# A change to a kernel

A Trainium2 kernel in raw Bass for eight cores. Each change is traced through the code before it is run; then its result is given, and at the end why.

## The inputs

From the reference program:

~~~python
kernel_name = 'mk_adj_resnorm_d1_adj_r2_7f86a3'
~~~

The reference program's inputs, by name, type and shape, before any split over the cores:

~~~text
x: float32 [4096, 128]
adj: float32 [4096, 4096]
L0_gnn_gat_W: float32 [3, 128, 128]
L0_gnn_gat_a: float32 [3, 256, 1]
L0_gnn_edge_Wih: float32 [384, 128]
L0_gnn_edge_Whh: float32 [384, 128]
L0_gnn_edge_bih: float32 [384]
L0_gnn_edge_bhh: float32 [384]
L0_gnn_node_Wih: float32 [384, 128]
L0_gnn_node_Whh: float32 [384, 128]
L0_gnn_node_bih: float32 [384]
L0_gnn_node_bhh: float32 [384]
~~~

## The kernel

This version passes the check below. Parts that the changes do not touch are left out, as marked.

~~~python
import numpy as np
from contextlib import ExitStack
import concourse.bass as bass
import concourse.mybir as mybir
from concourse.alu_op_type import AluOpType as ALU
CORES = 8
P = 128
N = 4096
T = N // P
R = N // CORES
RT = R // P
HEADS = 3
G3 = 3 * P
ALPHA = 0.2
NEG_INF = -9.0e15
EPS = 1e-5
DC = 3
CC = 3
NC = DC + CC * RT
UT = DC + CC
GN = 10
GX = GN - RT
CLASSES = 1 + RT
FIRST = CLASSES
TABD = P + R
TABC = P + P
PIECES = 4
PB = T // PIECES
PJ = PB * P
HB = T // 2
RC = CLASSES * HB
QB = 8
QUARTERS = T // QB
PARTS = 3
EC = HEADS * PARTS
EK = EC + PARTS
ECN = EC + PARTS
BIG = 3.0e38
CPACK = 4 * P + 2 * RC + T + 5 + G3 + 2 * HEADS + 12 + T
RB = 5
MR = 4
SKIP = 2 * N
# ... lines 43 to 46 left out
ACT = mybir.ActivationFunctionType
AX = mybir.AxisListType
def build(nc, d, out):
    ctx = ExitStack()
    with ctx:
        def sb(name, shape, dt=fp32):
            return ctx.enter_context(nc.sbuf_tensor(name, shape, dt))
        def sem(name):
            return ctx.enter_context(nc.semaphore(name))
        e_dram = nc.dram_tensor("e_rows", (2 * HEADS, N), fp32, kind="Internal").ap()
# ... lines 57 to 59 left out
        def within(pack, first, size, parts=0):
            x = pack[:, first:first + size]
            return x.rearrange("p (a b) -> p a b", a=parts) if parts else x
# ... lines 63 to 66 left out
        WT = within(cpack, C0 + T + 5, G3, HEADS)
# ... lines 68 to 72 left out
        W = within(lpack, 0, G3, HEADS)
# ... lines 74 to 77 left out
        identb = sb("identb", [P, P], bf16)
# ... lines 79 to 87 left out
        XH = sb("XH", [P, 2, R])
# ... lines 89 to 113 left out
        BIASD = sb("BIASD", [P, DC, R], bf16)
        BIASC = sb("BIASC", [P, CC * RT, P], bf16)
# ... lines 116 to 148 left out
        def at(start, size):
            return arena[:, start:start + size]
        def at16(start, size):
            return arena[:, start:start + size // 2].bitcast(bf16)
# ... lines 153 to 157 left out
        EARLY = 5 * N + MR * (QB * P // 2)
# ... lines 159 to 164 left out
        TAB = 7 * N + N // 2
        tabd = at(TAB, DC * TABD).rearrange("p (c f) -> p c f", f=TABD)
        tabc = at(TAB + DC * TABD, RT * CC * TABC).rearrange("p (c f) -> p c f", f=TABC)
        SC = [at(2 * N + k * R, R) for k in range(6)]
        SE = [at(2 * N + (11 + k) * R, R) for k in (0, 1, 2, 3, 0, 0)]
        gsum, yc, yo, EN, SN = (at(2 * N + (6 + k) * R, R) for k in range(5))
        yc, yo = (y.rearrange("p (t f) -> p t f", f=P) for y in (yc, yo))
        ST = at(6 * N, R)
        NS = at(6 * N + 2 * R, HEADS * R).rearrange("p (h i) -> p h i", h=HEADS)
# ... lines 174 to 182 left out
        psum = ctx.enter_context(nc.psum_tensor("psum", [P, 8, 512], fp32))
        bank = [psum[:, i, :] for i in range(8)]
        b16 = lambda i: bank[i].bitcast(bf16)
        EB, MISC, TB, NSB = 2, 3, (4, 5, 6), 7
        ARG = (5, 6)
        COUNT, RANK, TOTAL, PB7 = 4, 5, 6, 7
        list_of = (bank[MISC][:, 0:2 * FIRST], bank[PB7][:, 0:2 * (NC - FIRST)])
        self_of = (bank[PB7][:, 64:64 + FIRST * EC], bank[PB7][:, 128:128 + (NC - FIRST) * EC])
        COLS = (slice(0, FIRST), slice(FIRST, NC))
# ... lines 192 to 197 left out
        s_diag, s_neg, s_cnt, s_cls, s_tot, s_totb, s_rank, s_ranked, s_offmm, s_off, s_lval, s_onehot, s_list, s_idx = map(sem, (
            "s_diag", "s_neg", "s_cnt", "s_cls", "s_tot", "s_totb", "s_rank", "s_ranked", "s_offmm", "s_off", "s_lval", "s_onehot", "s_list", "s_idx"))
        s_u, s_ue, s_hn, s_xh, s_p6, s_p6e, s_psplit, s_memp, s_self, s_selfr, s_bconst = map(sem, (
            "s_u", "s_ue", "s_hn", "s_xh", "s_p6", "s_p6e", "s_psplit", "s_memp", "s_self", "s_selfr", "s_bconst"))
# ... lines 202 to 208 left out
        FIN = ("egates", "etanh", "ez", "eb", "epre", "en", "enew", "ngates", "ntanh", "nz", "nb", "npre", "nn", "nnew",
# ... lines 210 to 215 left out
        CH = [(None, 0), *((t, 0) for t in range(RT)), (None, 1), (None, 2), *((t, q) for t in range(RT) for q in range(1, CC))]
# ... lines 217 to 219 left out
        DENSE = [c for c in range(NC) if dense(c)]
# ... lines 221 to 223 left out
        def tab_of(c):
            return tabd[:, CH[c][1], :] if dense(c) else tabc[:, own_of(c), :]
        def tabx(c):
            return tab_of(c)[:, 0:P]
        def adj_of(c):
            return tab_of(c)[:, P:P + R] if dense(c) else tab_of(c)[:, P:2 * P]
        def own_cols(c):
            return iota[:, :, :].rearrange("p t i -> p (t i)") if dense(c) else iota[:, tile_of(c), :]
        def bias_all(c):
            return BIASD[:, CH[c][1], :] if dense(c) else BIASC[:, own_of(c), :]
        def bias_of(c, t):
            return BIASD[:, CH[c][1], t * P:(t + 1) * P] if dense(c) else BIASC[:, own_of(c), :]
        def adj_tile(c, t):
            return tab_of(c)[:, P + t * P:P + (t + 1) * P] if dense(c) else tab_of(c)[:, P:2 * P]
        def on_act(c, q):
            return q % 2 == 1
        def evictions(c, q):
            own = on_act(c, q)
            return s_eva if own else s_evd, sum(on_act(*divmod(k, QUARTERS)) == own for k in range(QUARTERS * c + q + 1))
        GROUPS = [*((t, 0, [DENSE[0], first_of(t)]) for t in range(RT)),
                  (2, 1, DENSE[1:]), (3, 1, DENSE[1:]),
# ... lines 245 to 249 left out
        MISC_OF = {2: 0, 3: 1, 4: 2, 5: 3, 7: 4, 8: 5, 9: 6, 11: 7, 13: 8, NC: 9}
        UNITS = [(i, t, u, c) for i, (t, k, chunks) in enumerate(GROUPS) for u, c in enumerate(chunks)]
# ... lines 252 to 256 left out
        end_of = lambda i: sum(size_of(k) for k in range(i + 1))
        accs = lambda n: sum(not starts(k) for k in range(n + 1))
        arg_bank = lambda n: bank[ARG[n % 2]][:, 0:G3]
        SLOT = {}
        for n_, at_ in enumerate([(4, 1), (4, 2), (5, 1), (5, 2), (6, 1), (6, 2), (7, 2), (7, 3), (9, 1), (9, 2), (10, 1), (10, 2),
                                  (11, 1), (11, 2), (12, 1), (12, 2), (13, 1), (13, 2), (14, 1), (14, 2)]):
            SLOT[at_] = n_
        TAIL = len(SLOT)
        FIRST_OUT = {(5, 1): 0, (6, 1): 1, (7, 1): 2, (8, 2): 3}
        SCALED = {9: 4, 10: 5, 12: 6, 14: 7}
        FINISHED = {10: 4, 11: 5, 13: 6}
        DIVIDED = {14: 0}
        EVENTS = [("a", 4), ("a", 5), ("a", 6), ("n", 0), ("a", 7), ("a", 8), ("n", 1), ("a", 9), ("n", 2), ("n", 3)]
        event = lambda kind, t: EVENTS.index((kind, t)) + 1
        LATE = EVENTS.index(("a", GN - 2))
        SPREAD = [TB[0]] * LATE + [EB, TB[0], EB, EB, ARG[0]]
        spread_bank = lambda kind, t: by_head(bank[SPREAD[event(kind, t) - 1]][:, 0:G3])
        NBC, NSET = 7 + RT, 8 + HEADS
        ALL = slice(0, R)
        HALF = [slice(k * R // 2, (k + 1) * R // 2) for k in range(2)]
        HT = RT // 2
        EDGE_BANKS = (0, 1, 0)
        SUM_BANK = (4, 3)
        NODE_BANKS = ((0, 1, SUM_BANK[0]), (6, 2, SUM_BANK[1]))
        part_of = lambda b, i: bank[b][:, 0:i.stop - i.start]
        def gate_x(b, k, j, i):
            return nc.tensor.matmul(part_of(b, i), Wh[:, k, j * P:(j + 1) * P], ownT[:, i], start=True, stop=False)
        def gate_in(b, k, j, src, i, first=False):
            return nc.tensor.matmul(part_of(b, i), Wi[:, k, j * P:(j + 1) * P], src[:, i], start=first, stop=True)
        def reset_act(act, k, s, pre, banks, i, n):
            S = SC if k else SE
            act.wait_ge(s[pre + "gates"], 3 * n + 1)
            nc.scalar.activation(S[0][:, i], part_of(banks[0], i), ACT.Tanh, scale=0.5, bias=gb[:, k, 0:1]).then_inc(s[pre + "tanh"], 1)
        def update_act(act, k, s, pre, banks, i, n):
            S = SC if k else SE
            act.wait_ge(s[pre + "gates"], 3 * n + 2)
            nc.scalar.activation(S[1][:, i], part_of(banks[1], i), ACT.Tanh, scale=0.5, bias=gb[:, k, 1:2]).then_inc(s[pre + "z"], 1)
            act.wait_ge(s[pre + "z"], n + 1)
            nc.scalar.activation(S[2][:, i], S[1][:, i], ACT.Identity, scale=-0.5, bias=half[:, 0:1]).then_inc(s[pre + "b"], 1)
        def gates_act(act, k, s, pre, banks, i, n):
            reset_act(act, k, s, pre, banks, i, n)
            update_act(act, k, s, pre, banks, i, n)
        def cand_act(act, k, s, pre, i, n):
            S = SC if k else SE
            act.wait_ge(s[pre + "pre"], n + 1)
            nc.scalar.activation(S[5][:, i], S[4][:, i], ACT.Tanh, bias=gb[:, k, 2:3]).then_inc(s[pre + "n"], 1)
        def cand_dve(dve, link, k, s, pre, banks, i, n):
            S = SC if k else SE
            dve.wait_ge(s[pre + "tanh"], n + 1)
            nc.vector.scalar_tensor_tensor(S[4][:, i], S[0][:, i], 1.0, XH[:, k, i], ALU.add, ALU.mult)
            dve.wait_ge(s[pre + "z"], n + 1)
            link(nc.vector.scalar_tensor_tensor(S[3][:, i], S[1][:, i], 1.0, ownT[:, i], ALU.add, ALU.mult))
            dve.wait_ge(s[pre + "gates"], 3 * n + 3)
            nc.vector.tensor_tensor(S[4][:, i], S[4][:, i], part_of(banks[2], i), ALU.add).then_inc(s[pre + "pre"], 1)
        def new_dve(dve, link, s, pre, dest, i, n):
            S = SC if pre == "n" else SE
            dve.wait_ge(s[pre + "n"], n + 1)
            dve.wait_ge(s[pre + "b"], n + 1)
            link(nc.vector.tensor_tensor(S[4][:, i], S[5][:, i], S[2][:, i], ALU.mult))
            nc.vector.scalar_tensor_tensor(dest[:, i], S[3][:, i], 0.5 if pre == "e" else 1.0, S[4][:, i], ALU.mult, ALU.add).then_inc(s[pre + "new"], 1)
        def edge_gate(s, j):
            b = EDGE_BANKS[j]
            if j < 2:
                gate_x(b, 0, j, ALL)
            gate_in(b, 0, j, ST, ALL, first=(j == 2)).then_inc(s["egates"], 1)
        def heads_sum(t):
            k, q = divmod(t, HT)
            for h in range(HEADS):
                last = nc.tensor.matmul(bank[SUM_BANK[k]][:, q * P:(q + 1) * P], W[:, h, :], NS[:, h, t * P:(t + 1) * P], start=(h == 0), stop=(h == HEADS - 1))
            return last
        def node_x(k):
            r, z, _ = NODE_BANKS[k]
            gate_x(r, 1, 0, HALF[k])
            gate_x(z, 1, 1, HALF[k])
        def node_in(pe, s, k):
            r, z, cand = NODE_BANKS[k]
            pe.wait_ge(s["sn"], k + 1)
            gate_in(r, 1, 0, SN, HALF[k]).then_inc(s["ngates"], 1)
            gate_in(z, 1, 1, SN, HALF[k]).then_inc(s["ngates"], 1)
            gate_in(cand, 1, 2, SN, HALF[k], first=True).then_inc(s["ngates"], 1)
        def node_gates(pe, s, k):
            node_x(k)
            node_in(pe, s, k)
        def result_rows(pe, s, k):
            pe.wait_ge(s["nnew"], k + 1)
            for q in range(HT):
                t = HT * k + q
                last = nc.tensor.transpose(bank[SUM_BANK[k]][:, q * P:(q + 1) * P], gsum[:, t * P:(t + 1) * P], ident[:, :])
            last.then_inc(s["tr"], 1)
        def node_in_act(act, s, k):
            act.wait_ge(s["wsum"], k + 1)
            nc.scalar.activation(SN[:, HALF[k]], part_of(SUM_BANK[k], HALF[k]), ACT.Copy, scale=1.0 / HEADS).then_inc(s["sn"], 1)
        def node_act(act, s, k):
            gates_act(act, 1, s, "n", NODE_BANKS[k], HALF[k], k)
        def deviation(act, s, k):
            act.wait_ge(s["y"], k + 1)
            nc.scalar.activation(rstd[:, HT * k:HT * (k + 1)], mv[:, HT * k:HT * (k + 1), 1], ACT.Sqrt, bias=eps[:, 0:1]).then_inc(s["sq"], 1)
        def node_cand(dve, link, s, k):
            cand_dve(dve, link, 1, s, "n", NODE_BANKS[k], HALF[k], k)
        def node_new(dve, link, s, k):
            dve.wait_ge(s["enew"], 1)
            nc.vector.scalar_tensor_tensor(SC[3][:, HALF[k]], SC[3][:, HALF[k]], 0.5, EN[:, HALF[k]], ALU.mult, ALU.add)
            new_dve(dve, link, s, "n", gsum, HALF[k], k)
        def moments(dve, link, s, k):
            dve.wait_ge(s["tr"], k + 1)
            mine = range(HT * k, HT * (k + 1))
            for t in mine:
                last = nc.vector.scalar_tensor_tensor(yc[:, t, :], bank[SUM_BANK[k]][:, (t - HT * k) * P:(t - HT * k + 1) * P], owndiag[:, t:t + 1], ownx[:, t, :], ALU.mult, ALU.add)
            link(last)
            for t in mine:
                last = nc.vector.bn_stats(st6[:, t, :], yc[:, t, :])
            link(last)
            for t in mine:
                last = nc.vector.bn_aggr(mv[:, t, :], st6[:, t, :])
            last.then_inc(s["y"], 1)
        def normalize(dve, link, s, k):
            dve.wait_ge(s["sq"], k + 1)
            link(nc.vector.reciprocal(rstd[:, HT * k:HT * (k + 1)], rstd[:, HT * k:HT * (k + 1)]))
            for t in range(HT * k, HT * (k + 1)):
                last = nc.vector.tensor_scalar(yo[:, t, :], yc[:, t, :], mv[:, t, 0:1], rstd[:, t:t + 1], ALU.subtract, ALU.mult)
            last.then_inc(s["norm"], 1)
        def store(sp, s):
            rows_ = out.rearrange("(t p) f -> p t f", p=P)
            for k in range(2):
                sp.wait_ge(s["norm"], k + 1)
                sp.dma_start(rows_[:, HT * k:HT * (k + 1), :], yo[:, HT * k:HT * (k + 1), :]).then_inc(s["out"], 16)
            sp.wait_ge(s["out"], 32)
        def rest(eng, run):
            eng.wait_ge(s_flag, 1)
            found = eng.value_load(flag[0:1, 0:1], min_val=0, max_val=1)
            eng.wait_ge(f["out"], 32)
            with eng.If(found > 0):
                run()
        @block.sync
        def _(sp):
            sp.dma_start(cpack[:, :], d["cpack"]).then_inc(s_const, 16)
            own = d["adj"][0:R, :].rearrange("(t p) j -> p t j", p=P)
            def piece(s):
                sp.dma_start(prow[s], own[:, :, s * PJ:(s + 1) * PJ]).then_inc(piece_in[s], 16)
            def features(k):
                sp.dma_start(xT[:, k * N // 2:(k + 1) * N // 2], d["xT"][:, k * N // 2:(k + 1) * N // 2]).then_inc(xT_in[k], 16)
# ... lines 398 to 408 left out
            def general():
# ... lines 410 to 420 left out
                for t in range(RT):
# ... lines 422 to 424 left out
                    for h in range(HEADS):
                        if t or h:
                            sp.wait_ge(g["att"], t * HEADS + h)
                        sp.dma_start(gEp, e_dram[h:h + 1, :].to_broadcast([P, N])).then_inc(g["ep"], 16)
                        sp.dma_start(gEm, e_dram[HEADS + h:HEADS + h + 1, :].to_broadcast([P, N])).then_inc(g["ep"], 16)
                store(sp, gf)
            rest(sp, general)
        @block.gpsimd
        def _(pool):
# ... lines 434 to 454 left out
            def gather_tab(c):
                if c >= RB:
                    pool.wait_ge(s_bias, c - RB + 1)
                src = d["tab"] if dense(c) else d[f"tab{tile_of(c)}"]
                pool.indirect_dma_start(tab_of(c), None, src, bass.IndirectOffsetOnAxis(gidx[:, c:c + 1], axis=0),
                                        bounds_check=last, oob_is_err=False).then_inc(tab_in[c % RB], 16)
            def gather_rows(c):
                if c >= RB:
                    pool.wait_ge(s_tr, QUARTERS * (c - RB + 1))
                    pool.wait_ge(s_nrow, 2 * (c - RB + 1))
                elif c:
                    pool.wait_ge(s_cnt, c)
                    pool.wait_ge(s_neg, c)
                pool.indirect_dma_start(crow(c), None, d["adj"], bass.IndirectOffsetOnAxis(gidx[:, c:c + 1], axis=0),
                                        bounds_check=last, oob_is_err=False).then_inc(adj_in[c % RB], 16)
            pool.wait_ge(s_zero, 2)
            pool.wait_ge(s_idx, 2)
            for c in range(NC):
                if c == FIRST:
                    pool.wait_ge(s_idx, 4)
                gather_tab(c)
                gather_rows(c)
        @block.vector
        def _(dve):
            count = [0]
            def link(ins):
                ins.then_inc(dve_done, 1)
                count[0] += 1
                dve.wait_ge(dve_done, count[0])
            def mark(ins):
                ins.then_inc(dve_done, 1)
                count[0] += 1
                return count[0]
            dve.wait_ge(s_const, 16)
            nc.vector.tensor_copy(identb[:, :], ident).then_inc(s_bconst, 1)
            nc.vector.tensor_copy(trib[:, :], tri).then_inc(s_bconst, 1)
            nc.vector.tensor_copy(lowb[:, :], low).then_inc(s_bconst, 1)
            nc.vector.tensor_copy(selhb[:, :, :], selc[0:EK, :].unsqueeze(2).to_broadcast([EK, HEADS, P])).then_inc(s_bconst, 1)
            nc.vector.tensor_copy(hib[:, :], hival).then_inc(s_bconst, 1)
            nc.vector.tensor_scalar(loops[:, :], diagT, 0.0, None, ALU.is_gt).then_inc(s_bconst, 1)
            for t in range(RT):
                nc.vector.tensor_scalar(iota[:, t, :], lanes0, float(t * P), None, ALU.add).then_inc(s_bconst, 1)
            nc.vector.tensor_copy(iota_sb, lanes0.unsqueeze(2).to_broadcast([P, P, HB])).then_inc(s_bconst, 1)
            dve.wait_ge(piece_in[0], 16)
            for t in range(RT):
# ... lines 500 to 502 left out
            def classes(j):
                dve.wait_ge(s_cnt, 2 * (j + 1))
                link(nc.vector.tensor_scalar(need4[:, j, :, :].rearrange("p b t -> p (b t)"), bank[COUNT][:, j * HB * RT:(j + 1) * HB * RT], 0.0, None, ALU.is_gt))
                link(nc.vector.tensor_reduce(tiles[:, j, :], need4[:, j, :, :], AX.X, ALU.add))
                m = mark(nc.vector.tensor_scalar(single[:, j, :], tiles[:, j, :], 1.0, None, ALU.is_equal))
                nc.vector.tensor_scalar(cls[:, j, 0, :], tiles[:, j, :], 1.0, None, ALU.is_gt).then_inc(s_cls, 1)
                dve.wait_ge(dve_done, m)
                nc.vector.tensor_tensor(cls[:, j, 1:CLASSES, :], need4[:, j, :, :].rearrange("p b t -> p t b"),
                                        single[:, j, :].unsqueeze(1).to_broadcast([P, RT, HB]), ALU.mult).then_inc(s_cls, 1)
            def total(j):
                dve.wait_ge(s_tot, j + 1)
                nc.vector.tensor_copy(totals[0:RC, j:j + 1], bank[TOTAL][0:RC, j:j + 1]).then_inc(s_totb, 1)
            def members(into, val, j, parts):
                flat = into.rearrange("p k q b -> p (k q) b")
                wide = [P, CLASSES, parts.stop - parts.start, HB]
                link(nc.vector.tensor_tensor(into, cls[:, j, :, :].unsqueeze(2).to_broadcast(wide), part_q[:, parts, j, :].unsqueeze(1).to_broadcast(wide), ALU.mult))
                nc.vector.tensor_tensor(val[:, 0, :, :], flat, hib[:, j * HB:(j + 1) * HB].unsqueeze(1).to_broadcast([P, flat.shape[1], HB]), ALU.mult).then_inc(s_lval, 1)
                nc.vector.tensor_scalar(val[:, 1, :, :], flat, lane, None, ALU.mult).then_inc(s_lval, 1)
            def members2(j):
                members(member2[:, j, :, :, :], listval2[:, j, :, :, :], j, slice(1, CC))
            def ranked(j):
                dve.wait_ge(s_rank, j + 1)
                link(nc.vector.tensor_tensor(ranks[:, :, :], bank[RANK][:, j * RC:(j + 1) * RC].rearrange("p (k b) -> p k b", b=HB), cls[:, j, :, :], ALU.mult))
                nc.vector.tensor_reduce(rank[:, j, :], ranks[:, :, :].rearrange("p k b -> p b k"), AX.X, ALU.add).then_inc(s_ranked, 1)
                dve.wait_ge(s_ranked, j + 1)
                nc.vector.tensor_scalar(turn[:, 0, :], rank[:, j, :], float(P), None, ALU.is_ge)
                nc.vector.tensor_scalar(part_q[:, 0, j, :], rank[:, j, :], float(P), None, ALU.is_lt)
                nc.vector.tensor_scalar(part_q[:, 2, j, :], rank[:, j, :], 2.0 * P, None, ALU.is_ge)
                link(nc.vector.tensor_scalar(turn[:, 1, :], rank[:, j, :], 2.0 * P, None, ALU.is_ge))
                nc.vector.tensor_tensor(part_q[:, 1, j, :], turn[:, 0, :], turn[:, 1, :], ALU.subtract)
                link(nc.vector.scalar_tensor_tensor(slot[:, :], turn[:, 0, :], -float(P), rank[:, j, :], ALU.mult, ALU.add))
                m = mark(nc.vector.scalar_tensor_tensor(slotb[:, :], turn[:, 1, :], -float(P), slot[:, :], ALU.mult, ALU.add))
                if j == 0:
                    members(member1[:, :, :].unsqueeze(2), listval1[:, :, :, :], 0, slice(0, 1))
                dve.wait_ge(dve_done, m)
                hb = HB // 2
                for k in range(2):
                    mine = slice(k * hb, (k + 1) * hb)
                    nc.vector.tensor_tensor(onehot[:, :, j * HB + k * hb:j * HB + (k + 1) * hb], iota_sb[:, :, mine],
                                            slotb[:, mine].unsqueeze(1).to_broadcast([P, P, hb]), ALU.is_equal).then_inc(s_onehot, 1)
            def numbered(j):
                n = COLS[j].stop - COLS[j].start
                dve.wait_ge(s_list, j + 1)
                block_, lane_ = list_of[j][:, 0:n], lanes[:, COLS[j]]
                link(nc.vector.tensor_copy(lane_, list_of[j][:, n:2 * n]))
                nc.vector.scalar_tensor_tensor(gidx[:, COLS[j]], block_, float(SKIP), lane_, ALU.add, ALU.add).then_inc(s_idx, 1)
                nc.vector.scalar_tensor_tensor(selfidx[:, COLS[j]], block_, selfoff, lane_, ALU.add, ALU.add).then_inc(s_idx, 1)
            def own_projections(j):
                if j == 0:
                    wide = [P, HB, FIRST, EC]
                    nc.vector.tensor_tensor(memP1, member1[:, :, :].rearrange("p k b -> p b k").unsqueeze(3).to_broadcast(wide),
                                            own9[:, 0:HB, :].unsqueeze(2).to_broadcast(wide), ALU.mult).then_inc(s_memp, 1)
                else:
                    wide = [P, HB, NC - FIRST, EC]
                    for k in range(2):
                        last = nc.vector.tensor_tensor(memP2[:, k * HB:(k + 1) * HB], member2[:, k, :, :, :].rearrange("p k q b -> p b (k q)").unsqueeze(3).to_broadcast(wide),
                                                       own9[:, k * HB:(k + 1) * HB, :].unsqueeze(2).to_broadcast(wide), ALU.mult)
                    last.then_inc(s_memp, 1)
            def own_read(j):
                dve.wait_ge(s_self, j + 1)
                nc.vector.tensor_reduce(selfP[:, COLS[j], :], self_of[j].rearrange("p (c h v) -> p c h v", h=HEADS, v=PARTS), AX.X, ALU.add).then_inc(s_selfr, 1)
            def split3(parts, val, rest_, done):
                link(nc.vector.tensor_copy(parts[0], val))
                link(nc.vector.tensor_tensor(rest_, val, parts[0], ALU.subtract))
                link(nc.vector.tensor_copy(parts[1], rest_))
                nc.vector.tensor_tensor(parts[2], rest_, parts[1], ALU.subtract).then_inc(done, 1)
            dve.wait_ge(s_set, NSET)
            dve.wait_ge(s_bconst, NBC)
            classes(0)
            total(0)
            ranked(0)
            numbered(0)
            dve.wait_ge(s_offmm, 1)
            nc.vector.tensor_scalar(off1[:, :], bank[TOTAL][:, 8:8 + RC], float(P), None, ALU.max).then_inc(s_off, 1)
            members2(0)
            dve.wait_ge(s_p6, 2)
            nc.vector.tensor_copy(P6[:, :, :].rearrange("p t k -> p (t k)"), bank[PB7][:, 0:T * 2 * HEADS]).then_inc(s_p6e, 1)
            dve.wait_ge(s_p6e, 1)
            heads9 = P9[:, :, 0:EC].rearrange("p t (h v) -> p t h v", v=PARTS)
            split3([heads9[:, :, :, v] for v in range(PARTS)], P6[:, :, 0:HEADS], Prest[:, :, 0:HEADS], s_psplit)
            dve.wait_ge(s_psplit, 1)
            link(nc.vector.tensor_tensor(own9[:, :, :], P9[:, :, 0:EC], loops[:, :].unsqueeze(2).to_broadcast([P, T, EC]), ALU.mult))
            own_projections(0)
            def prepare(c):
                dve.wait_ge(tab_in[c % RB], 16 * (c // RB + 1))
                if c == 0:
                    dve.wait_ge(s_idx, 2)
                if c == FIRST:
                    dve.wait_ge(s_idx, 4)
                return mark(nc.vector.scalar_tensor_tensor(adj_of(c), own_cols(c), selfidx[:, c:c + 1], adj_of(c), ALU.not_equal, ALU.mult))
            def bias(c, prepared):
                dve.wait_ge(dve_done, prepared)
                nc.vector.tensor_scalar(bias_all(c), adj_of(c), 0.0, NEG_INF, ALU.is_equal, ALU.mult).then_inc(s_bias, 1)
            def evict(c, q):
                n = QUARTERS * c + q
                dve.wait_ge(s_tr, n + 1)
                if n >= MR:
                    dve.wait_ge(s_e, n - MR + 1)
                nc.vector.tensor_scalar(maskT[n % MR].rearrange("p b s -> p (b s)"), b16(n % 2), BIG, 1.0, ALU.mult, ALU.min).then_inc(s_evd, 1)
            def linear(c):
                dve.wait_ge(s_e, QUARTERS * (c + 1))
                nc.vector.tensor_reduce(lin[:, c, :], bank[EB][:, 0:ECN].rearrange("p (h v) -> p h v", v=PARTS), AX.X, ALU.add).then_inc(s_eread, 1)
                dve.wait_ge(s_selfr, 1 if c < FIRST else 2)
                dve.wait_ge(s_bias, c + 1)
                dve.wait_ge(s_eread, c + 1)
                return mark(nc.vector.tensor_tensor(full[:, c, :], lin[:, c, 0:HEADS], selfP[:, c, :], ALU.subtract))
            def leaky(c, prev):
                dve.wait_ge(dve_done, prev)
                return mark(nc.vector.scalar_tensor_tensor(e[:, c, :], full[:, c, :], ALPHA, full[:, c, :], ALU.mult, ALU.max))
            def part(c, v, prev):
                dve.wait_ge(dve_done, prev)
                into = esplit[:, c % 2, 0:EC].rearrange("p (h v) -> p h v", v=PARTS)
                if v == 0:
                    if c >= 2:
                        dve.wait_ge(s_misc, c - 1)
                    return mark(nc.vector.tensor_copy(into[:, :, 0], e[:, c, :]))
                if v == 1:
                    return mark(nc.vector.tensor_copy(into[:, :, 1], erest[:, c % 2, :]))
                nc.vector.tensor_tensor(into[:, :, 2], erest[:, c % 2, :], into[:, :, 1], ALU.subtract).then_inc(s_esp, 1)
            def left(c, prev):
                dve.wait_ge(dve_done, prev)
                return mark(nc.vector.tensor_tensor(erest[:, c % 2, :], e[:, c, :], esplit[:, c % 2, 0:EC].rearrange("p (h v) -> p h v", v=PARTS)[:, :, 0], ALU.subtract))
            def chunk_max(c):
                dve.wait_ge(s_t, c + 1)
                if dense(c):
                    nc.vector.tensor_reduce(cmax[:, :, :, column(0, c)].rearrange("p t h -> p h t"),
                                            psum[:, TB[0]:TB[-1] + 1, :].rearrange("p h (t s) -> p h t s", s=P), AX.X, ALU.max).then_inc(s_max, 1)
                else:
                    nc.vector.tensor_reduce(cmax[:, tile_of(c), :, column(tile_of(c), c)], bank[TB[0]][:, 0:G3].rearrange("p (h s) -> p h s", s=P), AX.X, ALU.max).then_inc(s_max, 1)
            def group_max(i):
                t, k, chunks = GROUPS[i]
                dve.wait_ge(s_max, chunks[-1] + 1)
                link(nc.vector.tensor_reduce(mraw[:, i, :], cmax[:, t, :, 0:width(i)], AX.X, ALU.max))
                link(nc.vector.tensor_scalar(mneg[:, i, :], mraw[:, i, :], NEG_INF / 2, -1.0, ALU.max, ALU.mult))
                if k:
                    nc.vector.tensor_tensor(mdif[:, i - RT, :], mneg[:, i, :], mneg[:, group(t, k - 1), :], ALU.subtract).then_inc(s_dif, 1)
                if i >= 2:
                    dve.wait_ge(s_misc, 1 + [m for m in MISC_OF if MISC_OF[m] == i - 2][0])
                split3([msplit[:, i % 2, :, EC + v] for v in range(PARTS)], mneg[:, i, :], mrest[:, i, :], s_msp)
            def weigh(n):
                i, t, u, c = UNITS[n]
                dve.wait_ge(s_p, n + 1)
                if n >= 2:
                    dve.wait_ge(s_num, n - 1)
                nc.vector.tensor_tensor(wgt[n % 2], pex[n % 4], adj_tile(c, t).unsqueeze(1).to_broadcast([P, HEADS, P]), ALU.mult).then_inc(s_w, 1)
                if u == 1:
                    if i >= 2:
                        dve.wait_ge(s_den, i - 1)
                    nc.vector.tensor_tensor(acc[i % 2], pex[(n - 1) % 4], pex[n % 4], ALU.add).then_inc(s_acc, 1)
                elif u:
                    dve.wait_ge(s_acc, accs(n - 1))
                    nc.vector.tensor_tensor(acc[i % 2], acc[i % 2], pex[n % 4], ALU.add).then_inc(s_acc, 1)
            def mine(t):
                return NS[:, :, t * P:(t + 1) * P]
            def scaled(i):
                t, k, _ = GROUPS[i]
                dve.wait_ge(s_alpha, i - RT + 1)
                dve.wait_ge(s_dread, t + 1)
                dve.wait_ge(s_raw, group(t, k - 1) + 1)
                nc.vector.tensor_tensor(den1[:, t, :], den1[:, t, :], alpha[:, i - RT, :], ALU.mult)
                dve.wait_ge(s_spread, event("a", i))
                nc.vector.tensor_tensor(mine(t), mine(t), spread_bank("a", i), ALU.mult).then_inc(s_norm, 1)
            def finished(i):
                t = GROUPS[i][0]
                dve.wait_ge(s_norm, event("a", i))
                dve.wait_ge(s_den, i + 1)
                if not is_final(i):
                    link(nc.vector.tensor_tensor(den1[:, t, :], bank[NSB][:, G3:G3 + HEADS], den1[:, t, :], ALU.add))
                    nc.vector.tensor_tensor(mine(t), mine(t), by_head(bank[NSB][:, 0:G3]), ALU.add).then_inc(s_raw, 1)
                    return
                link(nc.vector.tensor_tensor(den[:, t, :], bank[NSB][:, G3:G3 + HEADS], den1[:, t, :], ALU.add))
                link(nc.vector.tensor_scalar(den[:, t, :], den[:, t, :], 1e-30, None, ALU.max))
                nc.vector.reciprocal(rden[:, t, :], den[:, t, :]).then_inc(s_rcp, 1)
                nc.vector.tensor_tensor(mine(t), mine(t), by_head(bank[NSB][:, 0:G3]), ALU.add).then_inc(s_raw, 1)
            def divided(t):
                dve.wait_ge(s_raw, final_of(t) + 1)
                dve.wait_ge(s_spread, event("n", t))
                nc.vector.tensor_tensor(mine(t), mine(t), spread_bank("n", t), ALU.mult).then_inc(s_norm, 1)
            bias(0, prepare(0))
            for c in range(NC):
# ... lines 683 to 690 left out
                    m = linear(c - 1)
                if c - 1 in MISC_OF:
                    group_max(MISC_OF[c - 1])
                if c:
                    m = leaky(c - 1, m)
                if c < NC - 1:
                    prepared = prepare(c + 1)
                if c:
                    m = part(c - 1, 0, m)
                    m = left(c - 1, m)
                if c < NC - 1:
                    bias(c + 1, prepared)
                if c:
                    m = part(c - 1, 1, m)
                    part(c - 1, 2, m)
                if c in FINISHED:
                    finished(FINISHED[c])
                if c == 1:
                    ranked(1)
                if (c, 1) in SLOT:
                    weigh(SLOT[c, 1])
                evict(c, 2)
                if c in DIVIDED:
                    divided(DIVIDED[c])
                if (c, 2) in SLOT:
                    weigh(SLOT[c, 2])
                if c in SCALED:
                    scaled(SCALED[c])
                if c == 0:
                    classes(1)
                    total(1)
                if c == 1:
                    members2(1)
                if c == 2:
                    numbered(1)
                    own_projections(1)
                if c == 3:
                    own_read(1)
            c = NC - 1
            chunk_max(c - 1)
            m = linear(c)
            m = leaky(c, m)
            m = part(c, 0, m)
            m = left(c, m)
            m = part(c, 1, m)
            part(c, 2, m)
            finished(GN - 3)
            weigh(TAIL)
            weigh(TAIL + 1)
            chunk_max(c)
            group_max(GN - 1)
            scaled(GN - 2)
            finished(GN - 2)
# ... lines 744 to 771 left out
            def general():
# ... lines 773 to 783 left out
                def scores_of(t):
                    dve.wait_ge(g["e"], QUARTERS * (t + 1))
                    link(nc.vector.tensor_reduce(lin6[:, :], bank[EB][:, 0:18].rearrange("p (k v) -> p k v", v=3), AX.X, ALU.add))
                    nc.vector.scalar_tensor_tensor(E6[:, t, :], lin6[:, :], ALPHA, lin6[:, :], ALU.mult, ALU.max).then_inc(g["edone"], 1)
                def off_diagonal(t):
                    dve.wait_ge(g[f"in{t % 2}"], 16 * (t // 2 + 1))
                    blk = gR[t % 2][:, t * P:(t + 1) * P]
                    nc.vector.tensor_tensor(blk, blk, off[:, :], ALU.mult).then_inc(g["off"], 1)
# ... lines 792 to 804 left out
                for t in range(RT):
# ... lines 806 to 808 left out
                    for h in range(HEADS):
# ... lines 810 to 818 left out
                        link(nc.vector.tensor_tensor(gB, gB, gC, ALU.add))
                        nc.vector.tensor_reduce(gmx[:, 1:2], gB, AX.X, ALU.max, negate=True).then_inc(g["mx"], 1)
                        dve.wait_ge(g["ex"], i + 1)
                        link(nc.vector.reciprocal(gmx[:, 3:4], gmx[:, 2:3]))
# ... lines 823 to 835 left out
            def negative(s):
                act.wait_ge(piece_in[s], 16)
                if s == 0:
                    act.wait_ge(s_diag, 1)
                if s >= 1:
                    act.wait_ge(s_neg, s)
                if s == PIECES - 1:
                    act.wait_ge(s_nrow, 2)
                nc.scalar.activation(at16(7 * N, N), rows[s], ACT.Relu, scale=-1.0, accum_out=negown[:, s:s + 1]).then_inc(s_neg, 1)
# ... lines 845 to 849 left out
            def check(c, q):
                i = 2 * c + q // 2
                act.wait_ge(adj_in[c % RB], 16 * (c // RB + 1))
                if i >= 2:
                    act.wait_ge(s_nrow, i - 1)
                act.wait_ge(s_neg, PIECES - 1 if c == 0 else PIECES)
                nc.scalar.activation(dump[i % 2], crow(c)[:, q * QB * P:(q + 1) * QB * P], ACT.Relu, scale=-1.0, accum_out=negrow[:, i:i + 1]).then_inc(s_nrow, 1)
            def evict(c, q):
                n = QUARTERS * c + q
                act.wait_ge(s_tr, n + 1)
                if n >= MR:
                    act.wait_ge(s_e, n - MR + 1)
                nc.scalar.activation(maskT[n % MR].rearrange("p b s -> p (b s)"), b16(n % 2), ACT.Sign).then_inc(s_eva, 1)
            def score_row(c):
                act.wait_ge(s_misc, c + 1)
                nc.scalar.activation(erow[:, c, :], b16(MISC)[0:EK, 0:P], ACT.Copy).then_inc(s_erow, 1)
            def max_row(m):
                i = MISC_OF[m]
                act.wait_ge(s_misc, m + 1)
                if i >= 2:
                    act.wait_ge(s_arg, end_of(i - 2))
                nc.scalar.activation(mrow[:, i % 2, :, :].rearrange("p h i -> p (h i)"), b16(MISC)[0:EK, P:P + G3], ACT.Copy).then_inc(s_mrow, 1)
            def exps(n):
                act.wait_ge(s_arg, n + 1)
                if n >= 4:
                    act.wait_ge(s_acc, accs(n - 4 + starts(n - 4)))
                nc.scalar.activation(pex[n % 4].rearrange("p h i -> p (h i)"), arg_bank(n), ACT.Exp).then_inc(s_p, 1)
            def support_out(t):
                act.wait_ge(s_sup, t + 1)
                nc.scalar.activation(ST[:, t * P:(t + 1) * P], bank[MISC][:, 2 * P:3 * P], ACT.Copy).then_inc(s_st, 1)
            def first_out(t):
                act.wait_ge(s_den, t + 1)
                nc.scalar.activation(den1[:, t, :], bank[NSB][:, G3:G3 + HEADS], ACT.Copy).then_inc(s_dread, 1)
                nc.scalar.activation(NS[:, :, t * P:(t + 1) * P], by_head(bank[NSB][:, 0:G3]), ACT.Copy).then_inc(s_raw, 1)
            def rescale(i):
                act.wait_ge(s_dif, i - RT + 1)
                nc.scalar.activation(alpha[:, i - RT, :], mdif[:, i - RT, :], ACT.Exp).then_inc(s_alpha, 1)
            def hidden(k):
                act.wait_ge(s_gb, 7)
                act.wait_ge(s_hn, k + 1)
                nc.scalar.activation(XH[:, k, :], bank[ARG[k]], ACT.Identity, scale=0.5, bias=gb[:, k, 3:4]).then_inc(s_xh, 1)
# ... lines 891 to 946 left out
                def gathered(n, dst):
                    for q in range(8):
                        act.wait_ge(g["agtr"], 8 * n + q + 1)
                        if q == 0 and n:
                            act.wait_ge(g["ag"], n)
                        nc.scalar.activation(gW[:, q * 512:(q + 1) * 512], bank[q % 2], ACT.Copy).then_inc(g["agev"], 1)
                    act.wait_ge(g["ag"], n + 1)
                    nc.scalar.activation(dst, bank[EB][:, 0:P], ACT.Copy).then_inc(g["agout"], 1)
# ... lines 955 to 970 left out
        def _(pe):
            def counts(s):
                pe.wait_ge(piece_in[s], 16)
                for b in range(PB):
                    for t in range(RT):
                        i = (s * PB + b) * RT + t
                        last = nc.tensor.matmul(bank[COUNT][:, i:i + 1], high(rows[s][:, t * PJ + b * P:t * PJ + (b + 1) * P]), onesb[:, :], start=True, stop=True)
                last.then_inc(s_cnt, 1)
            def projections(k):
                pe.wait_ge(s_ue, 1)
                pe.wait_ge(xT_in[k], 16)
                for b in range(k * HB, (k + 1) * HB):
                    done = nc.tensor.matmul(bank[PB7][:, b * 2 * HEADS:(b + 1) * 2 * HEADS], xT[:, b * P:(b + 1) * P], U6[:, :], start=True, stop=True)
                done.then_inc(s_p6, 1)
            flat = lambda x: x.rearrange("p k b -> p (k b)")
            def total(j):
                pe.wait_ge(s_cls, 2 * (j + 1))
                if j:
                    pe.wait_ge(s_off, 1)
                nc.tensor.matmul(bank[TOTAL][0:RC, j:j + 1], flat(cls[:, j, :, :]), onesb[:, :], start=True, stop=True).then_inc(s_tot, 1)
            def place(j):
                into = bank[RANK][:, j * RC:(j + 1) * RC]
                if j:
                    nc.tensor.matmul(into, ident, off1[:, :], start=True, stop=False)
                nc.tensor.matmul(into, trib[:, :], flat(cls[:, j, :, :]), start=(j == 0), stop=False)
                pe.wait_ge(s_totb, j + 1)
                nc.tensor.matmul(into, totals[0:RC, j:j + 1].to_broadcast([RC, P]), lowb[0:RC, 0:RC], start=False, stop=True).then_inc(s_rank, 1)
            def first_size():
                nc.tensor.matmul(bank[TOTAL][:, 8:8 + RC], totals[0:RC, 0:1].to_broadcast([RC, P]), lowb[0:RC, RC:2 * RC], start=True, stop=True).then_inc(s_offmm, 1)
            def numbers(j):
                pe.wait_ge(s_lval, 2 if j == 0 else 6)
                if j:
                    pe.wait_ge(s_selfr, 1)
                for b in range((j + 1) * HB):
                    if b % (HB // 2) == 0:
                        pe.wait_ge(s_onehot, 1 + b // (HB // 2))
                    val = listval1[:, :, :, b] if j == 0 else listval2[:, b // HB, :, :, b % HB]
                    last = nc.tensor.matmul(list_of[j], onehot[:, :, b], val.rearrange("p v c -> p (v c)"), start=(b == 0), stop=(b == (j + 1) * HB - 1))
                last.then_inc(s_list, 1)
            def own_projections(j):
                pe.wait_ge(s_memp, j + 1)
                if j:
                    pe.wait_ge(s_idx, 4)
                for b in range((j + 1) * HB):
                    val = (memP2 if j else memP1)[:, b, :, :]
                    last = nc.tensor.matmul(self_of[j], onehot[:, :, b], val.rearrange("p c k -> p (c k)"), start=(b == 0), stop=(b == (j + 1) * HB - 1))
                last.then_inc(s_self, 1)
            def hidden(k):
                pe.wait_ge(s_hx, 16)
                pe.wait_ge(s_max, 1)
                nc.tensor.matmul(bank[ARG[k]], Wh[:, k, 2 * P:], ownT, start=True, stop=True).then_inc(s_hn, 1)
            pe.wait_ge(s_set, NSET)
            pe.wait_ge(s_const, 16)
            for h in range(HEADS):
                for k in range(2):
                    last = nc.tensor.matmul(bank[0][:, 3 * k + h:3 * k + h + 1], WT[:, h, :], a12[:, 3 * k + h:3 * k + h + 1], start=True, stop=True)
            last.then_inc(s_u, 1)
            pe.wait_ge(s_diag, 1)
            counts(0)
            counts(1)
            pe.wait_ge(s_bconst, NBC)
            total(0)
            place(0)
            first_size()
            numbers(0)
            projections(0)
            projections(1)
            counts(2)
            own_projections(0)
            def evicted(c, q):
                pe.wait_ge(*evictions(c, q))
            def transpose(c, q):
                n = QUARTERS * c + q
                if q == 0:
                    pe.wait_ge(adj_in[c % RB], 16 * (c // RB + 1))
                if n == 0:
                    pe.wait_ge(s_ue, 1)
                if n >= 2:
                    evicted(*divmod(n - 2, QUARTERS))
                for b in range(QB):
                    k = q * QB + b
                    last = nc.tensor.transpose(b16(n % 2)[:, b * P:(b + 1) * P], high(crow(c)[:, k * P:(k + 1) * P]), identb[:, :])
                last.then_inc(s_tr, 1)
            def sums(c, q):
                if q == 0 and c:
                    pe.wait_ge(s_eread, c)
                evicted(c, q)
                for b in range(QB):
                    last = nc.tensor.matmul(bank[EB][:, 0:ECN], maskT[(QUARTERS * c + q) % MR][:, b, :], P9[:, q * QB + b, :], start=(q == 0 and b == 0), stop=(q == QUARTERS - 1 and b == QB - 1))
                last.then_inc(s_e, 1)
            rows_done, maxes_done, supports_done, spreads_done, biased_done, args_done, dense_done = ([0] for _ in range(7))
            def misc_free():
                if rows_done[0]:
                    pe.wait_ge(s_erow, rows_done[0])
                if maxes_done[0]:
                    pe.wait_ge(s_mrow, maxes_done[0])
                if supports_done[0]:
                    pe.wait_ge(s_st, supports_done[0])
            def misc(c):
# ... lines 1070 to 1074 left out
                if c == 0:
                    pe.wait_ge(s_idx, 2)
                if c < NC:
                    last = nc.tensor.transpose(b16(MISC)[0:EK, 0:P], esplit[:, c % 2, :], identb[:, :])
                    rows_done[0] += 1
                if c in MISC_OF:
                    for h in range(HEADS):
                        last = nc.tensor.transpose(b16(MISC)[0:EK, (1 + h) * P:(2 + h) * P], msplit[:, MISC_OF[c] % 2, h, :], identb[:, :])
                    maxes_done[0] += 1
                last.then_inc(s_misc, 1)
# ... lines 1085 to 1109 left out
            def args(n):
                i, t, u, c = UNITS[n]
                if u == 0:
                    pe.wait_ge(s_mrow, i + 1)
                if n >= 2:
                    pe.wait_ge(s_p, n - 1)
                else:
                    pe.wait_ge(s_xh, n + 1)
                pe.wait_ge(s_max, dense_done[0])
                args_done[0] = n + 1
                nc.tensor.matmul(by_head(arg_bank(n)), identb[:, :], bias_of(c, t).unsqueeze(1).to_broadcast([P, HEADS, P]), start=True, stop=False)
                nc.tensor.matmul(arg_bank(n), erow[:, c, :], mrow[:, i % 2, :, :].rearrange("p h i -> p (h i)"), start=False, stop=True).then_inc(s_arg, 1)
            def support(t):
                chunks = [*DENSE, first_of(t), *late_of(t)]
                pe.wait_ge(s_bias, last_of(t) + 1)
                misc_free()
                for c in chunks:
                    last = nc.tensor.matmul(bank[MISC][:, 2 * P:3 * P], tabx(c), adj_tile(c, t), start=(c == chunks[0]), stop=(c == chunks[-1]))
                last.then_inc(s_sup, 1)
                supports_done[0] += 1
            def weighted(n):
                i, t, u, c = UNITS[n]
                pe.wait_ge(s_w, n + 1)
                if u == 0:
                    pe.wait_ge(s_raw, i) if i else pe.wait_ge(s_selfr, 2)
                nc.tensor.matmul(bank[NSB][:, 0:G3], tabx(c), wgt[n % 2].rearrange("p h i -> p (h i)"), start=(u == 0), stop=ends(n)).then_inc(s_num, 1)
                if ends(n):
                    pe.wait_ge(s_acc, accs(n))
                    for h in range(HEADS):
                        last = nc.tensor.matmul(bank[NSB][:, G3 + h:G3 + h + 1], acc[i % 2][:, h, :], ones[:, 0:1], start=True, stop=True)
                    last.then_inc(s_den, 1)
            def spread(kind, t):
# ... lines 1142 to 1162 left out
                into = spread_bank(kind, t)
                by = alpha[:, t - RT, :] if kind == "a" else rden[:, t, :]
                for h in range(HEADS):
                    last = nc.tensor.matmul(into[:, h, :], by[:, h:h + 1].to_broadcast([P, P]), ident, start=True, stop=True)
                last.then_inc(s_spread, 1)
                spreads_done[0] += 1
            pe.wait_ge(s_psplit, 1)
            for c in range(NC):
                transpose(c, 0)
                if c:
                    sums(c - 1, 2)
                if c >= 2:
                    biased(c - 2)
                if (c - 1, 2) in SLOT:
                    weighted(SLOT[c - 1, 2])
                transpose(c, 1)
                if c:
                    sums(c - 1, 3)
                if c == 1:
                    place(1)
                if (c, 1) in SLOT:
                    args(SLOT[c, 1])
                if (c - 1, 3) in SLOT:
                    weighted(SLOT[c - 1, 3])
                if c in DIVIDED:
                    spread("n", DIVIDED[c])
                for t in range(RT):
                    if last_of(t) == c:
                        support(t)
                if c == 3:
                    own_projections(1)
                transpose(c, 2)
                sums(c, 0)
                if (c, 2) in SLOT:
                    args(SLOT[c, 2])
                if c in SCALED:
                    spread("a", SCALED[c])
                transpose(c, 3)
                sums(c, 1)
                if c:
                    misc(c - 1)
                if (c, 3) in SLOT:
                    args(SLOT[c, 3])
                if (c, 1) in SLOT:
                    weighted(SLOT[c, 1])
                if c == 1:
                    numbers(1)
                if c == 0:
                    counts(3)
                    total(1)
                if c == 3:
                    hidden(0)
                    hidden(1)
            c = NC - 1
            sums(c, 2)
            biased(c - 1)
            sums(c, 3)
            args(TAIL)
            args(TAIL + 1)
            weighted(TAIL - 1)
            misc(c)
            spread("a", GN - 2)
            biased(c)
            weighted(TAIL)
            weighted(TAIL + 1)
            misc(c + 1)
            spread("n", 1)
            args(TAIL + 2)
            args(TAIL + 3)
# ... lines 1232 to 1256 left out
            pe.wait_ge(s_chk, 1)
            nc.tensor.matmul(bank[NSB][0:1, 0:1], ones[:, 0:1], chk[:, 3:4], start=True, stop=True).then_inc(s_chkmm, 1)
            result_rows(pe, f, 1)
            def general():
# ... lines 1261 to 1317 left out
def kernel(x, adj, L0_gnn_gat_W, L0_gnn_gat_a, L0_gnn_edge_Wih, L0_gnn_edge_Whh, L0_gnn_edge_bih, L0_gnn_edge_bhh,
# ... lines 1319 to 1327 left out
    iota = np.tile(np.arange(N, dtype=f32), (P, 1))
# ... lines 1329 to 1331 left out
    consts = (1 - np.eye(P), np.eye(P), np.triu(np.ones((P, P)), 1), np.tile(lane, (P, 1)),
# ... lines 1333 to 1337 left out
    for core in range(CORES):
# ... lines 1339 to 1341 left out
        per_core.append({
# ... lines 1343 to 1345 left out
            "cpack": wide(*consts, np.tile((np.arange(T) * P - SKIP).astype(f32), (P, 1)), lane, np.full(P, SKIP), heads_of, *weights, diag.reshape(T, P).T),
# ... lines 1347 to 1351 left out
    d = {k: nc.dram_tensor("in_" + k, v.shape, mybir.dt.from_np(v.dtype), kind="ExternalInput").ap() for k, v in per_core[0].items()}
    out = nc.dram_tensor("out", (R, P), fp32, kind="ExternalOutput").ap()
# ... lines 1354 to 1357 left out
~~~

## The check

Each version is built for the chip and then run in the instruction-level simulator with its race detector on. The run must end, and the outputs must be finite and agree with the reference within bounds. A version can fail by a data race, a semaphore race, a deadlock, NaN or inf, wrong values, a read of memory that it has not written, or a refusal by the build. The simulator fills memory that was never written with NaN and refuses most reads of bytes that still belong to an earlier tile.

## Change 1, to the kernel above

~~~diff
--- before.py
+++ after.py
@@ -272,6 +272,7 @@
         SPREAD = [TB[0]] * LATE + [EB, TB[0], EB, EB, ARG[0]]
         spread_bank = lambda kind, t: by_head(bank[SPREAD[event(kind, t) - 1]][:, 0:G3])
         NBC, NSET = 7 + RT, 8 + HEADS
+        BUSY = {1: 8, 2: 6, 3: 4}
         ALL = slice(0, R)
         HALF = [slice(k * R // 2, (k + 1) * R // 2) for k in range(2)]
         HT = RT // 2
@@ -534,6 +535,8 @@
                 m = mark(nc.vector.scalar_tensor_tensor(slotb[:, :], turn[:, 1, :], -float(P), slot[:, :], ALU.mult, ALU.add))
                 if j == 0:
                     members(member1[:, :, :].unsqueeze(2), listval1[:, :, :, :], 0, slice(0, 1))
+                return m
+            def onehots(j, m):
                 dve.wait_ge(dve_done, m)
                 hb = HB // 2
                 for k in range(2):
@@ -570,7 +573,8 @@
             dve.wait_ge(s_bconst, NBC)
             classes(0)
             total(0)
-            ranked(0)
+            m = ranked(0)
+            onehots(0, m)
             numbered(0)
             dve.wait_ge(s_offmm, 1)
             nc.vector.tensor_scalar(off1[:, :], bank[TOTAL][:, 8:8 + RC], float(P), None, ALU.max).then_inc(s_off, 1)
@@ -706,7 +710,9 @@
                 if c in FINISHED:
                     finished(FINISHED[c])
                 if c == 1:
-                    ranked(1)
+                    placed = ranked(1)
+                if c == 2:
+                    numbered(1)
                 if (c, 1) in SLOT:
                     weigh(SLOT[c, 1])
                 evict(c, 2)
@@ -720,9 +726,9 @@
                     classes(1)
                     total(1)
                 if c == 1:
+                    onehots(1, placed)
                     members2(1)
                 if c == 2:
-                    numbered(1)
                     own_projections(1)
                 if c == 3:
                     own_read(1)
@@ -1037,6 +1043,10 @@
             projections(1)
             counts(2)
             own_projections(0)
+            def keep_busy(count):
+                for k in range(count):
+                    nc.tensor.matmul(bank[PB7][:, 2 * P:4 * P].rearrange("p (k i) -> p k i", i=P), identb[:, :],
+                                     identb[:, :].unsqueeze(1).to_broadcast([P, 2, P]), start=True, stop=True)
             def evicted(c, q):
                 pe.wait_ge(*evictions(c, q))
             def transpose(c, q):
@@ -1178,8 +1188,8 @@
                 transpose(c, 1)
                 if c:
                     sums(c - 1, 3)
-                if c == 1:
-                    place(1)
+                if c == 2:
+                    numbers(1)
                 if (c, 1) in SLOT:
                     args(SLOT[c, 1])
                 if (c - 1, 3) in SLOT:
@@ -1205,11 +1215,16 @@
                     args(SLOT[c, 3])
                 if (c, 1) in SLOT:
                     weighted(SLOT[c, 1])
-                if c == 1:
-                    numbers(1)
                 if c == 0:
+                    keep_busy(16)
                     counts(3)
+                    keep_busy(5)
                     total(1)
+                    keep_busy(4)
+                    place(1)
+                    keep_busy(4)
+                if c in BUSY:
+                    keep_busy(BUSY[c])
                 if c == 3:
                     hidden(0)
                     hidden(1)
~~~

### Trace

1. The diff, hunk by hunk.
 - `BUSY = {1: 8, 2: 6, 3: 4}`: a table of counts per chunk.
 - `ranked(j)` now returns `m`. Its tail becomes `onehots(j, m)`, which reads `iota_sb` and `slotb`, writes `onehot` and increments `s_onehot`.
 - The prologue calls `ranked(0)`, then `onehots(0, m)`.
 - DVE c=1: `placed = ranked(1)`. DVE c=2: `numbered(1)` moves ahead of `evict(2, 2)`.
 - DVE tail: `onehots(1, placed)` before `members2(1)` at c=1. `numbered(1)` leaves the c=2 tail.
 - New `keep_busy(count)` on PE: matmuls into `bank[PB7][:, 256:512]`, with no wait and no increment.
 - PE: `place(1)` moves from c=1 to the end of c=0, and `numbers(1)` moves from the end of c=1 to after `sums(1, 3)` in c=2.
 - PE: `keep_busy` 16+5+4+4 times at the end of c=0, then 8, 6 and 4 times at the end of c=1, 2 and 3.

2. The split of `ranked`. For j=0 the instruction order is unchanged. For j=1, does `slotb` survive until `onehots(1, placed)`? Only `evict(1, 2)` runs between them (no SLOT key has c=1), and it writes `maskT`. `dve_done` only grows, and `dve.wait_ge(dve_done, m)` still stands before the `is_equal`. `members2(1)` reads `part_q[:, 1:3, 1]`, written before the marked instruction, so that wait covers it. `s_onehot` still reaches 2, then 4. Closed.

3. `place(1)` at the end of c=0. Its reads are `off1`, `cls[:, 1]` and `totals[:, 1]`. PE `total(1)` just before waits for `s_cls` 4 and `s_off` 1, and `place` waits for `s_totb` 2. Could that deadlock? DVE reaches `classes(1)` after `evict(0, 2)`, which needs `s_tr` 3, already issued. `classes(1)` needs `s_cnt` 4, which `counts(3)` gives as the fourth increment. DVE `total(1)` then needs `s_tot` 2, issued before `place(1)`. No cycle. Bank 5 was last read by `ranked(0)`, and `numbers(0)` waited for the later `s_onehot`, so that read is over.

4. Bank 5 afterwards. `ranked(1)` reads it at DVE c=1, and chunk scores go to `TB` = 4, 5, 6 through `biased(0)` at PE c=2 (body left out). `transpose(2, 0)` has n=8 and waits for `evictions(1, 2)`. On DVE `evict(1, 2)` follows `ranked(1)` in a strict FIFO queue. The read is ordered before the write without the old `numbers(1)` position.

5. `numbers(1)` at PE c=2. It waits for `s_lval` 6 (2+2+2), `s_selfr` 1 and `s_onehot` 4, all produced by the DVE c=1 tail or earlier. DVE `numbered(1)` in c=2 needs `s_list` 2. Before it come `linear(1)`, needing `s_e` 8 from `sums(1, 3)`, which precedes `numbers(1)`, and `prepare(3)`, needing a pool gather. The pool wants `s_idx` 4 only at c=5. No deadlock is visible.

6. `keep_busy` operands. Output: 2*128 = 256 fp32 columns, 1 KiB inside one bank. `identb` is bf16 and is covered by `s_bconst` NBC. The moving operand has 256 columns, under 512. Before `weighted` begins, the data columns in bank 7 are P6 0:192, list 0:20, self(0) 64:109 and self(1) 128:218, all disjoint from 256:512. `start=True` clears written-bits across bank 7. Is a group open there? `numbers` and `own_projections` both end with `stop` with no `keep_busy` inside them, and `weighted` begins at c=4. No partial sum is lost.

7. Bank access is a separate question. The Trainium skill's PSUM page says that a TensorE write and a VectorE read of one bank × quadrant at once collide, even at disjoint columns, and that guards belong on the bank. `keep_busy` writes all four quadrants. The kernel guards bank 7 in this way: `numbers(1)` waits for `s_selfr` 1 although 0:20 and 64:109 are disjoint, and `own_projections(1)` waits for `s_idx` 4 although 128:218 and 0:20 are disjoint.

8. c=0: is `own_read(0)` before the 16 matmuls? Its call lies in left-out lines. PE has waited for `evictions(0, 0)` but not for `s_selfr`. If the read precedes `evict(0, 0)` it is ordered, otherwise not. Undecided.

9. c=1: PE has passed waits on evictions up to (1, 0) and (1, 1), plus `misc(0)`. `linear(0)` needs `s_selfr` 1, so `own_read(0)` precedes it on DVE, and `misc(0)` transposes `esplit`, made after `linear(0)`. `misc`'s wait lines are partly left out, but they would naturally cover that data. No other bank-7 read occurs there.

10. c=2: DVE order is `part(1, 2)`, `numbered(1)`, `evict(2, 2)`. `numbered(1)` reads bank 7 in three instructions after `s_list` 2. After `numbers(1)` PE runs `transpose(2, 2)` (waits (2, 0)), `sums(2, 0)`, `transpose(2, 3)` (n=11, waits (2, 1), an ACT eviction), `sums(2, 1)`, `misc(1)` and `keep_busy(6)`. The latest DVE work those need is (2, 0) and, for `misc(1)`, the data of `part(1, 2)`, which stands just before `numbered(1)`. No printed line waits for `s_idx` 4. It comes only in `own_projections(1)` at c=3. The six writes and the three reads are unordered.

11. c=3: `own_projections(1)` raises `s_self` to 2. DVE `own_read(1)` runs at the c=3 tail, after `evict(3, 2)`, and reads 128:218 of bank 7. PE goes on with `transpose(3, 2)`, `sums(3, 0)`, `transpose(3, 3)` (n=15, waits (3, 1)), `sums(3, 1)`, `misc(2)` and `keep_busy(4)`. `misc(2)` consumes data produced early in DVE c=3. The `s_selfr` 2 wait that protects this read stands in `weighted(0)`: `pe.wait_ge(s_raw, i) if i else pe.wait_ge(s_selfr, 2)`, executed at c=4. Before this change it preceded the next PE write to bank 7. Now four writes come ahead of it. Could `evictions(3, 2)` close it? `sums(3, 2)` and `transpose(4, 0)` wait for that, but both come at c=4, and `own_read(1)` is after that eviction anyway.

12. Weighing. The moved `place`, `numbers`, `numbered` and one-hot code holds in counts and order, and no data bytes or open groups are damaged. The bare `keep_busy` writes are not ordered against DVE reads of bank 7: `numbered(1)` at c=2 comes first, then `own_read(1)` at c=3, with c=0 possible. The missing order is certain on every schedule, though actual overlap in time is only possible. The forecast is a PSUM bank conflict reported as a data race. The remaining doubt is whether the two accesses must overlap in time to be reported.

Verdict before the run: it fails with a data race (chance of passing: 13 in 100).

### Result

The version failed with a data race.

~~~text
PsumBankConflict: PSUM bank conflict (core 0): PE WRITE(psum) and the earlier DVE READ(psum) both use PSUM bank 7, partitions 0-31, and nothing orders them: the earlier instruction is DVE instruction #53 and engine PE is only synchronized with DVE instructions through #52.
Prior Instruction I-385 : DVE TensorReduce wait:S[s_self]>=1 out=[dt.float32@selfP_set:[[45, 128], [1, 15]]] in=[dt.float32@psum_set+3648:[[4096, 128], [3, 15], [1, 3]]] op=AluOpType.add axis=AxisListType.X  update:S[s_selfr]++1
Current Instruction I-3430 :  PE Matmult out=[dt.float32@psum_set+3840:[[4096, 128], [1, 256]]] in=[dt.bfloat16@identb_set:[[128, 128], [0, 2], [1, 128]], dt.bfloat16@identb_set:[[128, 128], [1, 128]]] start_tensor_calc=True stop_tensor_calc=True tile_size=(128, 128) tile_position=(0, 0) 
~~~

## Trying a fix

The message names DVE I-385, a TensorReduce that waits for `s_self` 1 and raises `s_selfr`: `own_read(0)`. Step 8 left its place undecided. It is DVE #53. PE is synchronized only through #52, likely `evict(0, 0)`, when I-3430 writes columns 256:512 of bank 7. Disjoint columns do not help, since the guard is per bank. The added `keep_busy(16)` at c=0 set it off. Steps 10 and 11 give the same slip for `numbered(1)` before `keep_busy(6)` and `own_read(1)` before `keep_busy(4)`. A repair can make PE wait for `s_selfr` 1, `s_idx` 4 and `s_selfr` 2 at these places. Waits directly before the writes keep the filler and the moves, while every other bank holds live work in these chunks.

~~~diff
--- before.py
+++ after.py
@@ -1217,4 +1217,5 @@
                     weighted(SLOT[c, 1])
                 if c == 0:
+                    pe.wait_ge(s_selfr, 1)
                     keep_busy(16)
                     counts(3)
@@ -1224,4 +1225,8 @@
                     place(1)
                     keep_busy(4)
+                if c == 2:
+                    pe.wait_ge(s_idx, 4)
+                if c == 3:
+                    pe.wait_ge(s_selfr, 2)
                 if c in BUSY:
                     keep_busy(BUSY[c])
~~~

Each DVE read of bank 7 now precedes the next filler write. The waits should not deadlock: `own_projections(0)`, `numbers(1)` and `own_projections(1)` are issued before them, and #53 following #52 places `own_read(0)` ahead of the c=0 tail. DVE needs nothing later from PE to reach `numbered(1)` or `own_read(1)`. The remaining risk is a second fault in left-out lines, such as around `iota_sb` or `listval2`, which the moved code now reads later. It weighs little. Chance of passing: 86 in 100.

The patched version passed the check.

The run confirms that the bank-7 conflict is gone; the patched version was not run on a chip. The patch cures the fault and keeps all filler calls, but the filler can no longer overlap the bank-7 reads of three DVE calls: one instruction each in `own_read(0)` and `own_read(1)`, three in `numbered(1)`. The waits at c=2 and c=3 were not tested alone. "every other bank holds live work" is false: banks 4 and 6 are idle at the end of c=1. `evict(0, 0)` as #52 was a guess at left-out lines.

## Why change 1 failed

The rule comes from the message and the Trainium skill's PSUM page: a TensorE write and a VectorE read need ordering per bank × quadrant, even at disjoint columns. In the passing kernel the read by `own_read(0)` was safe, since PE's next bank-7 write was `numbers(1)`, which waits for `s_selfr` 1. A chip could be harmed: an overlap raises `PSUM_COLLISION` and mostly corrupts the read.

The trace in hindsight. Step 7's bank rule and steps 10 and 11 decided it, with the right cause. Step 8 left the reported pair undecided, as the call to `own_read(0)` stands in left-out lines; the message settles that it was unordered.

Step 12 is false in "`numbered(1)` at c=2 comes first", with c=0 only "possible": the conflict at `own_read(0)` was reported first. Step 10's "No printed line waits for `s_idx` 4. It comes only in `own_projections(1)` at c=3" holds only for the printed PE code, which is what the step needs; the Pool loop and `prepare(FIRST)` also wait for `s_idx` 4, on other engines.

Step 9 guessed that the left-out waits of `misc` "would naturally cover that data"; the printed lines do not settle it. The pairs at c=2 and c=3 were not reported on their own; the patched version keeps those writes and orders both pairs.

To carry over. When filler matmuls are added to a PSUM bank that another engine still reads, list every access of that bank by another engine in the quadrants that the filler writes, whatever the columns. For each such access and each filler call, find an order: PE waits for the access before the filler, or the other engine waits before the access for a count that PE raises once the filler is complete.
